# A change to a kernel

A Trainium2 kernel in raw Bass. Each change is traced through the code before it is run; then its result is given, and at the end why.

## The inputs

From the reference program:

~~~python
kernel_name = 'mk_sandwich_d2_jaxref_r8_e8e8c6'
~~~

The reference program's inputs, by name, type and shape:

~~~text
L0_attn_x: float32 [4, 512, 256]
L0_attn_W_in: float32 [1156, 256]
L0_attn_conv_w: float32 [640, 4]
L0_attn_conv_b: float32 [640]
L0_attn_A_log: float32 [4]
L0_attn_dt_bias: float32 [4]
L0_attn_D: float32 [4]
L0_attn_W_out: float32 [256, 512]
L0_ffn_W1: float32 [1024, 256]
L0_ffn_W2: float32 [256, 1024]
L0_ffn_W3: float32 [1024, 256]
L1_attn_memory: float32 [256, 128]
L1_attn_Wq: float32 [1024, 256]
L1_attn_Wk: float32 [1024, 128]
L1_attn_Wv: float32 [1024, 128]
L1_attn_Wo: float32 [256, 1024]
L1_attn_log_beta: float32 [8]
L1_attn_g_state: float32 [256]
L1_attn_b_state: float32 [256]
L1_attn_g_mem: float32 [128]
L1_attn_b_mem: float32 [128]
L1_ffn_ln1_w: float32 [256]
L1_ffn_ln2_w: float32 [256]
L1_ffn_kv_d_w: float32 [256, 64]
L1_ffn_q_d_w: float32 [256, 64]
L1_ffn_k_u_w: float32 [64, 128]
L1_ffn_v_u_w: float32 [64, 256]
L1_ffn_q_u_w: float32 [64, 128]
L1_ffn_rope_k_w: float32 [256, 128]
L1_ffn_rope_q_w: float32 [64, 128]
L1_ffn_o_w: float32 [256, 256]
L1_ffn_sh_gate: float32 [256, 128]
L1_ffn_sh_up: float32 [256, 128]
L1_ffn_sh_down: float32 [128, 256]
L1_ffn_r_gate: float32 [7, 256, 128]
L1_ffn_r_up: float32 [7, 256, 128]
L1_ffn_r_down: float32 [7, 128, 256]
L1_ffn_router_w: float32 [256, 7]
L1_ffn_router_b: float32 [7]
~~~

## The kernel

This version passes the check below. Parts that the changes do not touch are left out, as marked.

~~~python
from contextlib import ExitStack
import itertools
import numpy as np
import concourse.bass as bass
from concourse import mybir
F32 = mybir.dt.float32
BF16 = mybir.dt.bfloat16
ALU = mybir.AluOpType
ACT = mybir.ActivationFunctionType
AX = mybir.AxisListType
P = 128
B, S, D = 4, 512, 256
TPB = S // P
TILES = B * TPB
KD = D // P
# ... lines 16 to 19 left out
HID = 1024
HT = HID // P
NHM, NMEM, MD = 8, 256, 128
KN = NMEM // P
STEPS = 3
NHA, HDA, LAT = 16, 16, 64
NG = 4
# ... lines 27 to 29 left out
MASKED = -1e30
# ... lines 31 to 38 left out
def at(i, per, n):
    return i * per + n
# ... lines 41 to 44 left out
def load_block(nc, T, dram):
    with nc.Block() as block:
        @block.sync
        def _(sp):
# ... lines 49 to 58 left out
        def _(pool):
# ... lines 60 to 62 left out
def load_experts_block(nc, T, dram):
    with nc.Block() as block:
        @block.sync
        def _(sp):
            for name in LOAD_EXP:
                sp.dma_start(T[name][:], dram[name]).then_inc(T["s_exp"], 16)
def ssm_block(nc, T):
    X, ident, tri, vec, w_in, w_out = (T[n] for n in ("X", "ident", "tri", "vec", "w_in", "w_out"))
    col = lambda name: vec[:, VEC[name][0]:VEC[name][1]]
    sems = []
    with ExitStack() as ctx:
        def sb(name, shape, dt=F32):
            return ctx.enter_context(nc.sbuf_tensor(name, shape, dt))
# ... lines 76 to 78 left out
        bank = [ctx.enter_context(nc.psum_tensor(f"m_bank{i}", [P, 512], F32)) for i in range(8)]
        stats = sb("m_stats", [P, TPB, 6])
# ... lines 81 to 118 left out
        ms = sb("m_ms", [P, 1])
        ms_eps = sb("m_ms_eps", [P, 1])
        rms = sb("m_rms", [P, 1])
# ... lines 122 to 149 left out
        def _(dve):
# ... lines 151 to 282 left out
        def _(pool):
# ... lines 284 to 290 left out
            def chunks(b, more):
# ... lines 292 to 317 left out
                for t in range(TPB):
# ... lines 319 to 322 left out
                    before = t - 1 if t else None
# ... lines 324 to 344 left out
        def _(act):
# ... lines 346 to 368 left out
            def chunks(b, more):
                def chunk_inputs(t):
# ... lines 371 to 383 left out
                    act.activation(ecs[:, t % 2], bank[t % 2][0:DS, :].rearrange("p (h q) -> p h q", h=NH0),
                                   ACT.Exp).then_inc(exp_ready, 1)
                def chunk_columns(t):
# ... lines 387 to 389 left out
                    act.activation(yzT[:], bank[6][:], ACT.Copy).then_inc(yzT_ready, 1)
                chunk_inputs(0)
                chunk_inputs(1)
                for t in range(TPB):
                    act.wait_ge(yv_ready, at(b, TPB, t + 1))
                    act.activation(ysq[:], yv[:], ACT.Square, scale=float(DI) ** -0.5, accum_out=ms[:]).then_inc(ms_ready, 1)
# ... lines 396 to 409 left out
        def _(pe):
# ... lines 411 to 417 left out
            def projections(b, first):
# ... lines 419 to 424 left out
                for j in range(CJ):
                    n = P if j < NH0 else DS
                    c0 = DI + j * P if j < NH0 else 2 * DI + (j - NH0) * DS
# ... lines 428 to 512 left out
def ffn_block(nc, T):
    X, ident, w1, w3, fly, had = (T[n] for n in ("X", "ident", "w1", "w3", "fly", "had"))
    with ExitStack() as ctx:
        def sb(name, shape, dt=F32):
            return ctx.enter_context(nc.sbuf_tensor(name, shape, dt))
        def sem(name):
            return ctx.enter_context(nc.semaphore(name))
        bank = [ctx.enter_context(nc.psum_tensor(f"f_bank{i}", [P, 512], F32)) for i in range(8)]
        stats = sb("f_stats", [P, TPB, 6])
# ... lines 522 to 527 left out
        act_gate = sb("f_act_gate", [P, 2, S])
# ... lines 529 to 540 left out
        GATE, UP, ROWS, OUT = 0, 2, 4, 6
        block = ctx.enter_context(nc.Block())
        @block.gpsimd
        def _(pool):
# ... lines 545 to 575 left out
        def _(dve):
            def group(g, final):
# ... lines 578 to 584 left out
                for t in range(TPB):
# ... lines 586 to 591 left out
                    dve.tensor_tensor(X[:, g * TPB + t, :], X[:, g * TPB + t, :], onorm[:, t % 2, :],
                                      ALU.add).then_inc(x_ready, 1)
# ... lines 594 to 598 left out
        def _(act):
# ... lines 600 to 603 left out
            def group(g, final):
                for j in range(HT):
# ... lines 606 to 608 left out
                    act.activation(act_gate[:, j % 2, :], bank[GATE + j % 2][:], ACT.Silu).then_inc(gate_ready, 1)
# ... lines 610 to 612 left out
            for j in range(HT // 2):
                act.wait_ge(had_done, j + 1)
                act.activation(w2h[:, 2 * j:2 * j + 2, :], bank[j][:], ACT.Copy,
                               scale=float(HID) ** -0.5).then_inc(w2h_ready, 1)
# ... lines 617 to 622 left out
        def _(pe):
# ... lines 624 to 659 left out
def memory_weights_block(nc, T):
    memory, wq, wk, wv, wo, ident, vec, G1, G2, G3 = (T[n] for n in (
        "memory", "wq", "wk", "wv", "wo", "ident", "vec", "G1", "G2", "G3"))
    col = lambda name: vec[:, VEC[name][0]:VEC[name][1]]
    with ExitStack() as ctx:
        def sb(name, shape, dt=F32):
            return ctx.enter_context(nc.sbuf_tensor(name, shape, dt))
        def sem(name):
            return ctx.enter_context(nc.semaphore(name))
        bank = [ctx.enter_context(nc.psum_tensor(f"w_bank{i}", [P, 512], F32)) for i in range(8)]
        stats = sb("w_stats", [P, KN, 6])
# ... lines 671 to 676 left out
        KT = sb("w_KT", [P, NHM, NMEM])
        VT = sb("w_VT", [P, NHM, NMEM])
# ... lines 679 to 685 left out
        def _(dve):
# ... lines 687 to 708 left out
        def _(pool):
# ... lines 710 to 714 left out
        def _(act):
            act.activation(beta[:], col("log_beta"), ACT.Exp).then_inc(beta_ready, 1)
# ... lines 717 to 720 left out
            for j in range(NHM // 2):
                act.wait_ge(kv_done, 2 * j + 1)
                for i in range(2):
                    last = act.activation(KT[:, 2 * j + i, :], bank[2 * j][:, i * NMEM:(i + 1) * NMEM], ACT.Copy,
                                          scale=beta[:, 2 * j + i:2 * j + i + 1])
                last.then_inc(kt_ready, 1)
            for n, (G, h) in enumerate(products):
                if n % 2 == 0:
                    act.wait_ge(g_done, n + 1)
                    act.activation(G[:, h, :, :], bank[n % 8][:], ACT.Copy).then_inc(act_out, 1)
        @block.tensor
        def _(pe):
# ... lines 733 to 746 left out
            for n, (G, h) in enumerate(products):
                if n >= 8:
                    pe.wait_ge(dve_out if n % 2 else act_out, (n - 8) // 2 + 1)
                for piece in range(2):
                    lhs = (wq if G is G1 else VT)[:, h, piece * P:(piece + 1) * P]
# ... lines 752 to 759 left out
LANES = 4
# ... lines 761 to 767 left out
        self.first, self.last = self.step == 0, self.step == STEPS - 1
def memory_block(nc, T):
    X, ident, vec, G1, G2, G3 = (T[n] for n in ("X", "ident", "vec", "G1", "G2", "G3"))
    col = lambda name, k: vec[:, VEC[name][0] + k:VEC[name][0] + k + 1]
    with ExitStack() as ctx:
        def sb(name, shape, dt=F32):
            return ctx.enter_context(nc.sbuf_tensor(name, shape, dt))
        def sem(name):
            return ctx.enter_context(nc.semaphore("r_" + name))
        bank = ctx.enter_context(nc.psum_tensor("r_bank", [P, 8, 512], F32))
        SC, TB, ROWS, OUT = 0, 4, 6, 7
# ... lines 779 to 801 left out
        stats = sb("r_stats", [P, LANES, 6])
# ... lines 803 to 836 left out
        def _(dve):
            def tile_stats(a):
# ... lines 839 to 842 left out
                dve.bn_aggr(mv[:, a.lane, :], stats[:, a.lane, :]).then_inc(stats_ready, 1)
# ... lines 844 to 865 left out
            def bound(a):
# ... lines 867 to 871 left out
                dve.tensor_reduce(neg8[:, a.lane], back[:, a.lane], AX.X, ALU.max, negate=True).then_inc(bound_ready, 1)
# ... lines 873 to 886 left out
            def weights(a, *heads):
                if not a.live:
                    return
                dve.wait_ge(shift_ready[PASSES - 1], of_unit(a))
                for h in heads:
                    dve.tensor_scalar(u[a.lane][:, h, :], u[a.lane][:, h, :], shift[:, a.lane, h:h + 1], 0.0, ALU.add,
                                      ALU.max).then_inc(dve_weights, 1)
            def out_stats(a):
# ... lines 895 to 897 left out
                norm_stats(dve, bank[:, OUT, 0:D], ostats[:], omv[:]).then_inc(ostats_ready, 1)
            def out_norm(a):
# ... lines 900 to 904 left out
                dve.tensor_tensor(X[:, a.tile, :], X[:, a.tile, :], onorm[:], ALU.add).then_inc(x_ready, 1)
# ... lines 906 to 939 left out
        def _(pool):
# ... lines 941 to 971 left out
            def running_sum(a, i):
# ... lines 973 to 978 left out
                pool.tensor_tensor(to[:, a.lane, :, PAD:], src[:, a.lane, :, PAD:],
                                   src[:, a.lane, :, PAD - back_by:PAD + TOP - back_by], ALU.add).then_inc(made, 1)
# ... lines 981 to 992 left out
            def add_gap(a):
# ... lines 994 to 996 left out
                pool.tensor_tensor(room[:, a.lane], room[:, a.lane], back[:, a.lane], ALU.add).then_inc(gap_ready, 1)
            def add_room(a):
# ... lines 999 to 1001 left out
                pool.tensor_tensor(room[:, a.lane], room[:, a.lane], inv_k[:], ALU.add).then_inc(room_ready, 1)
# ... lines 1003 to 1012 left out
            def second_moment(a, k):
# ... lines 1014 to 1019 left out
                pool.tensor_tensor(s2[:, a.lane], spread[:, a.lane], meansq[:, a.lane], ALU.add).then_inc(s2_ready[k], 1)
# ... lines 1021 to 1058 left out
        def _(act):
            def tile_columns(a):
# ... lines 1061 to 1063 left out
                if a.tile >= 2:
                    before = Unit(a.m - 2 if a.tile % LANES >= 2 else a.m - 2 - LANES * (STEPS - 1))
                    act.wait_ge(scores_done, of_unit(before, NPAIR, NPAIR))
                for i in range(KD):
                    last = act.activation(xnT[:, a.tile % 2, i, :], bank[:, ROWS, i * P:(i + 1) * P], ACT.Identity,
                                          scale=col("g_state", i), bias=col("b_state", i))
# ... lines 1070 to 1087 left out
            def newton_root(a, k):
# ... lines 1089 to 1091 left out
                act.activation(root[:, a.lane], s2[:, a.lane], ACT.Sqrt, scale=1.0 / NMEM).then_inc(root_ready[k], 1)
            def weights(a, *heads):
                if not a.live:
                    return
                act.wait_ge(shift_ready[PASSES - 1], of_unit(a))
                for h in heads:
                    act.activation(u[a.lane][:, h, :], u[a.lane][:, h, :], ACT.Relu,
                                   bias=shift[:, a.lane, h:h + 1]).then_inc(act_weights, 1)
# ... lines 1100 to 1140 left out
        def _(pe):
# ... lines 1142 to 1150 left out
            def score(a, *pairs):
                if not a.live:
                    return
                for p in pairs:
# ... lines 1155 to 1160 left out
                    for h in (2 * p, 2 * p + 1):
                        for i in range(2):
                            lhs = xnT[:, a.tile % 2, i, :] if a.first else wT[:, a.lane, h, i, :]
                            last = pe.matmul(scores[:, h, :], lhs, (G1 if a.first else G2)[:, h, i, :], start=i == 0, stop=i == 1)
                    last.then_inc(scores_done, 1)
            def transpose(a, *pairs):
                if not a.live:
                    return
                for p in pairs:
                    pe.wait_ge(dve_weights, of_unit(a, len(DVE_HEADS), sum(h <= 2 * p + 1 for h in DVE_HEADS)))
                    if any(h // 2 == p for h in ACT_HEADS):
                        pe.wait_ge(act_weights, of_unit(a, len(ACT_HEADS), sum(h <= 2 * p + 1 for h in ACT_HEADS)))
                    if a.m * NPAIR + p >= 2:
                        pe.wait_ge(wT_ready, of_unit(a, NPAIR, p - 1))
                    for i in range(4):
                        h, piece = 2 * p + i // KN, i % KN
# ... lines 1177 to 1179 left out
            def output(a, *pairs):
                if not (a.live and a.last):
                    return
                for p in pairs:
# ... lines 1184 to 1186 left out
                    for i in range(4):
                        h, piece = 2 * p + i // KN, i % KN
# ... lines 1189 to 1201 left out
def experts_block(nc, T, out):
    X, ident, vec = T["X"], T["ident"], T["vec"]
    kvq_d, k_pe, q_pe, q_rot, rk_pe, rk_rot = (T[n] for n in ("kvq_d", "k_pe", "q_pe", "q_rot", "rk_pe", "rk_rot"))
    cos_t, sin_t, v_u, o_w = (T[n] for n in ("cos_t", "sin_t", "v_u", "o_w"))
    router, before = T["router"], T["before"]
    gate, up, down = T["gate"], T["up"], T["down"]
# ... lines 1208 to 1223 stand in the diff
        def sem(name):
# ... lines 1225 to 1231 stand in the diff
        var = sb("e_var", [P, TPB])
        rms = sb("e_rms", [P, TPB])
        omv = sb("e_omv", [P, TPB, 2])
        orstd = sb("e_orstd", [P, TPB])
        x0 = sb("e_x0", [P, TPB, D])
        h_rows = sb("e_h_rows", [P, TPB, D])
        xr = sb("e_xr", [P, TPB, D])
        xT = sb("e_xT", [P, KD, S])
        hT = sb("e_hT", [P, KD, S])
        kvT = sb("e_kvT", [LAT + 1, S])
        qdT = sb("e_qdT", [LAT, S])
        part_a = sb("e_part_a", [P, 2, S])
# ... lines 1244 to 1257 stand in the diff
        AOT = sb("e_AOT", [P, KD, S])
        ms = sb("e_ms", [P, TPB])
        r3 = sb("e_r3", [P, TPB])
        logits = sb("e_logits", [P, TPB, NR])
        expl = sb("e_expl", [P, TPB, NR])
        prob = sb("e_prob", [P, TPB, NR])
        above = sb("e_above", [P, TPB, NR, NR])
        tie = sb("e_tie", [P, TPB, NR, NR])
# ... lines 1266 to 1275 stand in the diff
        block = ctx.enter_context(nc.Block())
        def keys(kb):
# ... lines 1278 to 1284 stand in the diff
        def _(dve):
# ... lines 1286 to 1294 stand in the diff
                dve.drain()
                for t in range(TPB):
                    last = dve.bn_aggr(mv[:, t, :], stats[:, t, :])
                last.then_inc(R["stats"], 1)
            def rms_rows(b):
                dve.wait_ge(R["rms"], at(b, 1, 1))
                for t in range(TPB):
                    last = dve.tensor_scalar(xr[:, t, :], X[:, b * TPB + t, :], mv[:, t, 0:1], rms[:, t:t + 1],
                                             ALU.subtract, ALU.mult)
                last.then_inc(R["xr"], 1)
# ... lines 1305 to 1308 left out
            def latent(b):
                dve.wait_ge(R["lat_done"], at(b, 2, 2))
                dve.tensor_copy(qdT[:], bank[5][0:LAT, :]).then_inc(R["qd"], 1)
            def rope(b, n):
                scale = float(HDA) ** -0.5 if n % 2 else 1.0
                dve.wait_ge(R["a_done"], at(b, 2 * NG, n + 1))
                if n >= 2:
                    dve.wait_ge(R["kq"], at(b, 2 * NG, n - 1))
                dve.scalar_tensor_tensor(part_a[:, n % 2, :], bank[6], scale, cos_t[:], ALU.mult, ALU.mult)
# ... lines 1318 to 1335 stand in the diff
                dve.reciprocal(den[:], o[:, :, :, HDA:HA])
                dve.drain()
                dve.tensor_tensor(AO[:, :, g * 4 * HDA:(g + 1) * 4 * HDA].rearrange("p i (j c) -> p i j c", j=4),
# ... lines 1339 to 1348 stand in the diff
                rms_rows(b)
                normed_rows(b)
                latent(b)
                for n in range(2 * NG):
                    rope(b, n)
                first_max(b)
            def route(b):
                dve.wait_ge(R["logits_done"], at(b, 1, 1))
                rb = vec[:, VEC["router_b"][0]:VEC["router_b"][1]]
                dve.tensor_tensor(logits[:], bank[4][:, 0:TPB * NR].rearrange("p (t e) -> p t e", e=NR),
                                  rb.unsqueeze(1).to_broadcast([P, TPB, NR]), ALU.add).then_inc(R["logits"], 1)
# ... lines 1360 to 1384 left out
            def combine(b, e):
                for t in range(TPB):
# ... lines 1387 to 1389 left out
                    last = dve.scalar_tensor_tensor(h_rows[:, t, :], bank[4 + t // 2][:, t % 2 * D:(t % 2 + 1) * D], share,
                                                    h_rows[:, t, :], ALU.mult, ALU.add)
                    if t % 2:
                        last.then_inc(R["acc"], 1)
            def body(b, more):
# ... lines 1395 to 1404 stand in the diff
                if more:
                    rms_rows(b + 1)
                    latent(b + 1)
                divide(b, NG - 1)
                for t in range(TPB):
                    if t % 2 == 0:
                        dve.wait_ge(R["proj_done"], at(b, 2, t // 2 + 1))
                    dve.tensor_tensor(h_rows[:, t, :], x0[:, t, :], bank[4 + t // 2][:, t % 2 * D:(t % 2 + 1) * D],
                                      ALU.add).then_inc(R["h"], 1)
                if more:
                    dve.wait_ge(R["xT_in_psum"], at(b + 1, 1, 1))
# ... lines 1416 to 1424 left out
                for e in range(NEXP):
                    dve.wait_ge(R["up_done"], at(b, NEXP, e + 1))
                    dve.wait_ge(R["act_gate"], at(b, NEXP, e + 1))
# ... lines 1428 to 1453 left out
        def _(sp):
            x_dram = out.rearrange("b (t p) d -> p b t d", p=P)
            for b in range(B):
                sp.wait_ge(R["x_out"], b + 1)
                sp.dma_start(x_dram[:, b], X[:, b * TPB:(b + 1) * TPB, :]).then_inc(T["s_out"], 16)
        @block.gpsimd
        def _(pool):
            eps, half_neg = T["eps"][:, 0:TPB], T["half_neg"][:, 0:TPB]
            def first_norms(b):
                pool.wait_ge(R["stats"], at(b, 1, 1))
                pool.tensor_tensor(var[:], mv[:, :, 1], eps, ALU.add)
                pool.drain()
                pool.tensor_tensor(rstd[:], var[:], half_neg, ALU.pow)
                pool.drain()
                pool.tensor_tensor(var[:], rstd[:], rstd[:], ALU.mult)
                pool.drain()
                pool.tensor_tensor(var[:], var[:], mv[:, :, 1], ALU.mult)
                pool.drain()
                pool.tensor_tensor(var[:], var[:], eps, ALU.add)
                pool.drain()
                pool.tensor_tensor(rms[:], var[:], half_neg, ALU.pow)
                pool.drain()
                pool.tensor_tensor(rms[:], rms[:], rstd[:], ALU.mult).then_inc(R["rms"], 1)
            def add_parts(b):
                for n in range(2 * NG):
                    pool.wait_ge(R["parts"], at(b, 2 * NG, n + 1))
                    pool.tensor_tensor((QT if n % 2 else KT)[:, n // 2, :], part_a[:, n % 2, :], part_b[:, n % 2, :],
# ... lines 1481 to 1499 stand in the diff
                pool.tensor_tensor(r3[:], var[:], half_neg, ALU.pow).then_inc(R["r3"], 1)
                if more:
                    add_parts(b + 1)
                pool.wait_ge(R["ostats"], at(b, 1, 1))
                pool.tensor_tensor(var[:], omv[:, :, 1], eps, ALU.add)
# ... lines 1505 to 1508 left out
        def _(act):
            def columns(b):
                act.wait_ge(R["xT_in_psum"], at(b, 1, 1))
                for k in range(KD):
                    last = act.activation(xT[:, k, :], bank[2 + k], ACT.Copy, scale=col("ln1_w", k))
                last.then_inc(R["xT"], 1)
            def latent(b):
                act.wait_ge(R["lat_done"], at(b, 2, 1))
# ... lines 1517 to 1567 stand in the diff
                    latent(b + 1)
                for n in range(2):
                    act.wait_ge(R["aot_in_psum"], at(b, 2, n + 1))
                    for t in (2 * n, 2 * n + 1):
                        last = act.activation(AOT[:, :, t * P:(t + 1) * P],
                                              bank[n][:, t % 2 * D:(t % 2 + 1) * D].rearrange("p (k q) -> p k q", k=KD),
                                              ACT.Copy)
                    last.then_inc(R["aot"], 1)
                for t in range(TPB):
                    act.wait_ge(R["h"], at(b, TPB, t + 1))
                    act.activation(AO[:, t, :], h_rows[:, t, :], ACT.Square, scale=float(D) ** -0.5,
                                   accum_out=ms[:, t:t + 1]).then_inc(R["ms"], 1)
# ... lines 1580 to 1582 left out
                for k in range(KD):
                    last = act.activation(hT[:, k, :], bank[2 + k], ACT.Copy, scale=col("ln2_w", k))
                last.then_inc(R["hT"], 1)
                act.wait_ge(R["logits"], at(b, 1, 1))
                act.activation(expl[:], logits[:], ACT.Exp, scale=-1.0).then_inc(R["expl"], 1)
                for e in range(NEXP):
                    act.wait_ge(R["gate_done"], at(b, NEXP, e + 1))
# ... lines 1590 to 1604 stand in the diff
                        last = pe.transpose(bank[2 + k][:, t * P:(t + 1) * P], xr[:, t, k * P:(k + 1) * P], ident[:])
                return last
            def columns(b):
                pe.wait_ge(R["xr"], at(b, 1, 1))
                to_columns().then_inc(R["xT_in_psum"], 1)
            def latents(b):
                pe.wait_ge(R["xT"], at(b, 1, 1))
                for n in range(2):
# ... lines 1613 to 1615 left out
                    last.then_inc(R["lat_done"], 1)
            def values(b):
                pe.wait_ge(R["kv"], at(b, 1, 1))
                for n in range(2):
# ... lines 1620 to 1622 left out
                    last.then_inc(R["v_done"], 1)
            def keys_or_queries(b, n):
                gs = slice(n // 2 * P, (n // 2 + 1) * P)
                if n == 0:
                    pe.wait_ge(R["qd"], at(b, 1, 1))
                else:
                    pe.wait_ge(R["parts"], at(b, 2 * NG, n))
                if n % 2 == 0:
                    pe.matmul(bank[6], k_pe[:, gs], kvT[:], start=True, stop=False)
                    for k in range(KD):
                        last = pe.matmul(bank[6], rk_pe[:, k, gs], xT[:, k, :], start=False, stop=k == KD - 1)
                    last.then_inc(R["a_done"], 1)
                    for k in range(KD):
                        last = pe.matmul(bank[7], rk_rot[:, k, gs], xT[:, k, :], start=k == 0, stop=k == KD - 1)
                else:
# ... lines 1638 to 1690 stand in the diff
                    last = pe.transpose(bank[ROWS][:, i * P:(i + 1) * P], OT[:, i * P:(i + 1) * P], ident[:])
                last.then_inc(R["o_rows"], 1)
# ... lines 1693 to 1700 stand in the diff
                latents(b)
                values(b)
                for n in range(2 * NG):
                    keys_or_queries(b, n)
                first_max(b)
            def expert_down(b, e):
                pe.wait_ge(R["hidden"], at(b, NEXP, e + 1))
                for t in range(TPB):
                    if e and t % 2 == 0:
                        pe.wait_ge(R["acc"], at(b, NEXP * 2, (e - 1) * 2 + t // 2 + 1))
                    last = pe.matmul(bank[4 + t // 2][:, t % 2 * D:(t % 2 + 1) * D],
                                     hidden[:, e % 2, t * P:(t + 1) * P], down[:, e, :], start=True, stop=True)
                    if t % 2:
# ... lines 1714 to 1733 stand in the diff
                if more:
                    latents(b + 1)
                pe.wait_ge(R["ao"], at(b, NG, NG))
                for n in range(2):
                    for t in (2 * n, 2 * n + 1):
                        for k in range(KD):
                            c0 = (t % 2 * KD + k) * P
                            last = pe.transpose(bank[n][:, c0:c0 + P], AO[:, t, k * P:(k + 1) * P], ident[:])
                    last.then_inc(R["aot_in_psum"], 1)
                if more:
                    pe.wait_ge(R["kv"], at(b + 1, 1, 1))
                    pe.wait_ge(R["qd"], at(b + 1, 1, 1))
# ... lines 1746 to 1783 left out
                if more:
                    first_max(b + 1)
                    pe.wait_ge(R["acc"], at(b, NEXP * 2, NEXP * 2))
            turns(pe, front, body)
LOAD_SSM = ("vec", "ident", "tri", "w_in", "w_out")
# ... lines 1789 to 1795 stand in the diff
    def place(ctx, names):
        for name in names:
            T[name] = ctx.enter_context(nc.sbuf_tensor(name, list(shapes[name]), F32))
    with ExitStack() as keep:
        for name in ("s_x", "s_ssm", "s_ffn", "s_mem", "s_moe", "s_exp", "s_out"):
            T[name] = keep.enter_context(nc.semaphore(name))
        T["X"] = keep.enter_context(nc.sbuf_tensor("X", [P, TILES, D], F32))
# ... lines 1803 to 1807 left out
        for name, at0, width in zip(LOAD_MEM, itertools.accumulate(widths, initial=0), widths):
            view = T["mem_arena"][:, at0:at0 + width]
            T[name] = view.rearrange("p (a b) -> p a b", a=shapes[name][1]) if len(shapes[name]) == 3 else view
        with ExitStack() as layer0:
            place(layer0, ("w_in", "w_out") + LOAD_FFN)
            T["fly"] = layer0.enter_context(nc.sbuf_tensor("fly", [P, HT, D], F32))
# ... lines 1814 to 1830 left out
        with nc.Block() as block:
            @block.sync
            def _(sp):
                if upto < 4:
                    for b in range(B):
                        sp.dma_start(out.rearrange("b (t p) d -> p b t d", p=P)[:, b],
                                     T["X"][:, b * TPB:(b + 1) * TPB, :]).then_inc(T["s_out"], 16)
                sp.wait_ge(T["s_out"], 16 * B)
# ... lines 1839 to 1841 left out
def rows(a, parts=P):
    return np.ascontiguousarray(a.reshape(-1, parts, a.shape[-1]).transpose(1, 0, 2))
def shape_constants():
    f = np.float32
    ident = np.eye(P, dtype=f)
# ... lines 1847 to 1856 left out
    for j in range(4):
        o = 32 * j
        cos_t[o:o + rd] = 1.0
        cos_t[o + HDA] = 1.0
        cos_t[o + rd:o + rd + 4] = cos
        cos_t[o + rd + 4:o + HDA] = cos
        sin_t[o + rd:o + rd + 4] = -sin
        sin_t[o + rd + 4:o + HDA] = sin
# ... lines 1865 to 1873 stand in the diff
    out = {}
    out["x"] = np.ascontiguousarray(g("L0_attn_x").reshape(TILES, P, D).transpose(1, 0, 2))
    vec = np.zeros((P, NVEC), np.float32)
    def put(name, a):
        vec[0:a.shape[0], VEC[name][0]:VEC[name][1]] = a
    rep = lambda a: np.repeat(a[None], P, axis=0)
# ... lines 1880 to 1883 left out
    for j in range(CJ):
        c0, n = (j * P, P) if j < NH0 else (DI + (j - NH0) * DS, DS)
# ... lines 1886 to 1904 left out
    def pad_heads(w, first, swap=False):
# ... lines 1906 to 1948 left out
~~~

## The check

Each version is built for the chip and then run in the instruction-level simulator with its race detector on. The run must end, and the outputs must be finite and agree with the reference within bounds. A version can fail by a data race, a semaphore race, a deadlock, NaN or inf, wrong values, a read of memory that it has not written, or a refusal by the build. The simulator fills memory that was never written with NaN and refuses most reads of bytes that still belong to an earlier tile.

## Change 1, to the kernel above

~~~diff
--- before.py
+++ after.py
@@ -1208,16 +1208,10 @@
     col = lambda name, k: vec[:, VEC[name][0] + k:VEC[name][0] + k + 1]
     HA = HDA + 1
     SLOT = 32
-    PIECES = [(i, pair) for i in reversed(range(TPB)) for pair in range(2)]
-    NP = len(PIECES)
-    FILLS = []
-    for j in (0, 2):
-        FILLS += [[(j, 0, 0)], [(j, 1, 0), (j, 3, 3 * P)], [(j, 2, 0), (j + 1, 2, 2 * P)],
-                  [(j + 1, 1, 0), (j + 1, 3, 3 * P)], [(j + 1, 0, 0)]]
-    NF = len(FILLS)
-    LAST_FILL = [max(n for n, f in enumerate(FILLS) if any(j == e[0] for e in f)) + 1 for j in range(4)]
-    FIRST_FILL = [min(n for n, f in enumerate(FILLS) if any(j == e[0] for e in f)) for j in range(4)]
-    SLOTS = 3
+    LOOKS = [[(3, 0)], [(2, 0), (0, 3 * P)], [(1, 0)]]
+    NL = 4 * len(LOOKS)
+    WAVES = [[(0, 0)], [(1, 0), (3, 3 * P)], [(2, 0)]]
+    NW = len(WAVES)
     with ExitStack() as ctx:
         def sb(name, shape, dt=F32):
             return ctx.enter_context(nc.sbuf_tensor(name, shape, dt))
@@ -1225,7 +1219,7 @@
             return ctx.enter_context(nc.semaphore(name))
         banks = ctx.enter_context(nc.psum_tensor("e_banks", [P, 8, 512], F32))
         bank = [banks[:, i, :] for i in range(8)]
-        FILL, VALUES, ROWS = 4, 6, 7
+        LOOK, WAVE, VALUES, ROWS = 0, 2, 6, 7
         stats = sb("e_stats", [P, TPB, 6])
         mv = sb("e_mv", [P, TPB, 2])
         rstd = sb("e_rstd", [P, TPB])
@@ -1244,14 +1238,11 @@
         part_b = sb("e_part_b", [P, 2, S])
         KT = sb("e_KT", [P, NG, S])
         QT = sb("e_QT", [P, NG, S])
-        V = sb("e_V", [P, TPB, NHA, P])
-        ident_b = sb("e_ident_b", [P, P], BF16)
-        mask_q = sb("e_mask_q", [P, P], BF16)
-        mask_k = sb("e_mask_k", [P, P], BF16)
+        V = sb("e_V", [P, TPB, NHA, SLOT])
         NM = sb("e_NM", [P, TPB, 4, SLOT])
-        QP = sb("e_QP", [P, 4, S])
-        QA = sb("e_QA", [P, 4, S])
-        PT = sb("e_PT", [P, SLOTS, S])
+        seen = sb("e_seen", [P, 2, S])
+        QA = sb("e_QA", [P, 2, S])
+        PT = [sb(f"e_PT{w}", [P, 4, S if w < 2 else 2 * P]) for w in range(NW)]
         OT = sb("e_OT", [P, S])
         den = sb("e_den", [P, TPB, 4, 1])
         AO = sb("e_AO", [P, TPB, D])
@@ -1266,10 +1257,10 @@
         rank = sb("e_rank", [P, TPB, NR])
         w = sb("e_w", [P, TPB, NR])
         wsum = sb("e_wsum", [P, TPB, 1])
-        act_gate = PT[:, 0:2, :]
+        act_gate = PT[0][:, 0:2, :]
         hidden = AOT
-        names = ("setup", "zeros", "stats", "rms", "xr", "xT_in_psum", "xT", "lat_done", "kv", "qd", "a_done", "b_done", "parts",
-                 "kq", "v_done", "v", "qp", "piece", "max", "nm_done", "qa", "fill", "pt", "pv_done", "ot", "o_rows", "ao",
+        names = ("zeros", "stats", "rms", "xr", "xT_in_psum", "xT", "lat_done", "kv", "qd", "a_done", "b_done", "parts",
+                 "kq", "v_done", "v", "look", "max", "nm_done", "qa", "wave", "pt", "causal", "pv_done", "ot", "o_rows", "ao",
                  "aot_in_psum", "aot", "proj_done", "h", "ms", "r3", "hn", "hT_in_psum", "hT", "logits_done", "logits",
                  "expl", "gate_done", "up_done", "act_gate", "hidden", "down_done", "acc", "ostats", "orstd", "x_out")
         R = {n: sem("e_" + n) for n in names}
@@ -1278,7 +1269,7 @@
             return (TPB - kb) * P
         def turns(eng, front, body):
             front(0)
-            with eng.Fori(0, B - 1) as b:
+            for b in range(B - 1):
                 body(b, True)
             body(B - 1, False)
         @block.vector
@@ -1286,9 +1277,6 @@
             dve.memset(NM[:], 0.0)
             dve.memset(kvT[LAT:LAT + 1, :], 1.0)
             dve.wait_ge(T["s_moe"], 16 * len(LOAD_MOE))
-            dve.tensor_copy(ident_b[:], ident[:])
-            dve.tensor_copy(mask_q[:], T["mask_q"][:])
-            dve.tensor_copy(mask_k[:], T["mask_k"][:]).then_inc(R["setup"], 1)
             def row_stats(b):
                 for t in range(TPB):
                     dve.bn_stats(stats[:, t, :], X[:, b * TPB + t, :])
@@ -1318,18 +1306,18 @@
                 dve.wait_ge(R["b_done"], at(b, 2 * NG, n + 1))
                 dve.scalar_tensor_tensor(part_b[:, n % 2, :], bank[7], scale, sin_t[:], ALU.mult,
                                          ALU.mult).then_inc(R["parts"], 1)
-            def take_max(b, g, m):
-                i, pair = PIECES[m]
-                dve.wait_ge(R["piece"], at(b, NG * NP, g * NP + m + 1))
-                dve.tensor_reduce(NM[:, i, 2 * pair:2 * pair + 2, HDA], banks[:, 2 * pair:2 * pair + 2, 0:(i + 1) * P],
-                                  AX.X, ALU.max, negate=True).then_inc(R["max"], 1)
+            def take_max(b, g, n):
+                dve.wait_ge(R["look"], at(b, NG * NL, g * NL + n + 1))
+                j = n % 4
+                for i, c0 in LOOKS[n // 4]:
+                    width = (i + 1) * P
+                    last = dve.tensor_tensor_reduce(out=seen[:, n % 2, c0:c0 + width], in0=bank[LOOK + n % 2][:, c0:c0 + width],
+                                                    in1=T["mask_q"][:, S - width:], scale=-1.0, scalar=-MASKED,
+                                                    op0=ALU.add, op1=ALU.min, accum_out=NM[:, i, j, HDA:HA])
+                last.then_inc(R["max"], 1)
             def augment(b, g):
                 dve.wait_ge(R["nm_done"], at(b, NG, g + 1))
-                for j in range(4):
-                    if g:
-                        dve.wait_ge(R["fill"], at(b, NG * NF, (g - 1) * NF + LAST_FILL[j]))
-                    hp = slice(SLOT * j, SLOT * (j + 1))
-                    dve.tensor_tensor(QA[hp, j, :], bank[ROWS][hp, :], QT[hp, g, :], ALU.add).then_inc(R["qa"], 1)
+                dve.tensor_tensor(QA[:, g % 2, :], bank[ROWS], QT[:, g, :], ALU.add).then_inc(R["qa"], 1)
             def divide(b, g):
                 dve.wait_ge(R["o_rows"], at(b, NG, g + 1))
                 o = bank[ROWS].rearrange("p (i j c) -> p i j c", i=TPB, j=4)
@@ -1339,10 +1327,8 @@
                                   o[:, :, :, 0:HDA], den[:].to_broadcast([P, TPB, 4, HDA]),
                                   ALU.mult).then_inc(R["ao"], 1)
             def first_max(b):
-                for m in range(NP):
-                    take_max(b, 0, m)
-                if isinstance(b, int) and b == 0:
-                    dve.wait_ge(R["zeros"], 2)
+                for n in range(NL):
+                    take_max(b, 0, n)
                 augment(b, 0)
             def front(b):
                 row_stats(b)
@@ -1395,10 +1381,10 @@
                 for g in range(NG):
                     if more and g == 2:
                         row_stats(b + 1)
-                    for n in range(NP):
+                    for n in range(NL):
                         if g + 1 < NG:
                             take_max(b, g + 1, n)
-                        if n == 2 and g:
+                        if n == NL // 2 and g:
                             divide(b, g - 1)
                     if g + 1 < NG:
                         augment(b, g + 1)
@@ -1481,19 +1467,24 @@
                                        ALU.add).then_inc(R["kq"], 1)
             def front(b):
                 first_norms(b)
-                for t in range(TPB):
-                    pool.memset(V[:, t, :, :], 0.0)
+                pool.memset(V[:], 0.0)
+                pool.memset(ms[:], 0.0)
                 pool.drain()
-                for j in range(4):
-                    last = pool.memset(V[:, :, j::4, SLOT * j + HDA:SLOT * j + HA], 1.0)
-                last.then_inc(R["zeros"], 1)
-                pool.memset(ms[:], 0.0)
-                pool.memset(QP[:], 0.0)
-                pool.memset(QA[:], 0.0).then_inc(R["zeros"], 1)
+                pool.memset(V[:, :, :, HDA:HA], 1.0).then_inc(R["zeros"], 1)
                 add_parts(b)
+            def causal(b, g, w):
+                pool.wait_ge(R["pt"], at(b, NG * NW, g * NW + w + 1))
+                for _, c0 in WAVES[w]:
+                    diagonal = PT[w][:, :, c0:c0 + P]
+                    last = pool.affine_select(diagonal, diagonal, [[0, 4], [1, P]], ALU.is_ge, 0.0, base=0,
+                                              channel_multiplier=-1)
+                last.then_inc(R["causal"], 1)
             def body(b, more):
-                if more:
-                    first_norms(b + 1)
+                for g in range(NG):
+                    for w in range(NW):
+                        causal(b, g, w)
+                    if more and g == 2:
+                        first_norms(b + 1)
                 pool.wait_ge(R["ms"], at(b, TPB, TPB))
                 pool.tensor_tensor(var[:], ms[:], eps, ALU.add)
                 pool.drain()
@@ -1517,51 +1508,34 @@
                 act.activation(kvT[0:LAT, :], bank[4][0:LAT, :], ACT.Copy).then_inc(R["kv"], 1)
             def values(b):
                 if isinstance(b, int) and b == 0:
-                    act.wait_ge(R["setup"], 1)
                     act.wait_ge(R["zeros"], 1)
                 for n in range(2):
                     act.wait_ge(R["v_done"], at(b, 2, n + 1))
-                    v = bank[n].rearrange("p (t g j c) -> p t g j c", t=2, j=4, c=HDA)
                     for t in range(2):
-                        for j in range(4):
-                            last = act.activation(V[:, 2 * n + t, j::4, SLOT * j:SLOT * j + HDA], v[:, t, :, j, :],
-                                                  ACT.Copy)
+                        last = act.activation(V[:, 2 * n + t, :, 0:HDA],
+                                              bank[n][:, t * D:(t + 1) * D].rearrange("p (h c) -> p h c", c=HDA), ACT.Copy)
                     last.then_inc(R["v"], 1)
             def front(b):
                 columns(b)
                 latent(b)
                 values(b)
-                act.wait_ge(R["zeros"], 2)
-                pad_queries(b, 0)
-                pad_queries(b, 1)
-            def pad_queries(b, g):
-                if g == 0:
-                    act.wait_ge(R["kq"], at(b, 2 * NG, 2))
-                else:
-                    act.wait_ge(R["piece"], at(b, NG * NP, g * NP))
-                for j in range(4):
-                    hp = slice(SLOT * j, SLOT * (j + 1))
-                    last = act.activation(QP[hp, j, :], QT[hp, g, :], ACT.Copy)
-                last.then_inc(R["qp"], 1)
-            def weights(b, f):
-                act.wait_ge(R["fill"], at(b, NG * NF, f + 1))
-                if f >= SLOTS:
-                    act.wait_ge(R["pv_done"], at(b, NG * NF, f + 1 - SLOTS))
-                width = sum(keys(kb) for _, kb, _ in FILLS[f % NF])
-                act.activation(PT[:, f % SLOTS, 0:width], bank[FILL + f % 2][:, 0:width], ACT.Exp).then_inc(R["pt"], 1)
+            def weights(b, g, w):
+                act.wait_ge(R["wave"], at(b, NG * NW, g * NW + w + 1))
+                if g:
+                    act.wait_ge(R["pv_done"], at(b, NG * NW, (g - 1) * NW + w + 1))
+                width = PT[w].shape[2]
+                act.activation(PT[w][:], banks[:, WAVE:WAVE + 4, 0:width], ACT.Exp).then_inc(R["pt"], 1)
             def group_values(b, g):
-                act.wait_ge(R["pv_done"], at(b, NG * NF, (g + 1) * NF))
+                act.wait_ge(R["pv_done"], at(b, NG * NW, (g + 1) * NW))
                 if g:
                     act.wait_ge(R["o_rows"], at(b, NG, g))
                 act.activation(OT[:], bank[VALUES], ACT.Copy).then_inc(R["ot"], 1)
             def body(b, more):
                 for g in range(NG):
-                    for n in range(NF):
-                        weights(b, g * NF + n)
-                        if n == 0 and g:
+                    for w in range(NW):
+                        weights(b, g, w)
+                        if w == 0 and g:
                             group_values(b, g - 1)
-                        if n == NP and g + 2 < NG:
-                            pad_queries(b, g + 2)
                 group_values(b, NG - 1)
                 if more:
                     columns(b + 1)
@@ -1590,15 +1564,11 @@
                     if e >= 2:
                         act.wait_ge(R["hidden"], at(b, NEXP, e - 1))
                     act.activation(act_gate[:, e % 2, :], bank[e % 2], ACT.Silu).then_inc(R["act_gate"], 1)
-                if more:
-                    pad_queries(b + 1, 0)
-                    pad_queries(b + 1, 1)
             turns(act, front, body)
         @block.tensor
         def _(pe):
             pe.wait_ge(T["s_moe"], 16 * len(LOAD_MOE))
             pe.wait_ge(T["s_exp"], 16 * len(LOAD_EXP))
-            pe.wait_ge(R["setup"], 1)
             def to_columns():
                 for k in range(KD):
                     for t in range(TPB):
@@ -1638,53 +1608,45 @@
                     pe.matmul(bank[6], q_pe[:, gs], qdT[:], start=True, stop=True).then_inc(R["a_done"], 1)
                     last = pe.matmul(bank[7], q_rot[:, gs], qdT[:], start=True, stop=True)
                 last.then_inc(R["b_done"], 1)
-            def piece(b, g, m):
-                i, pair = PIECES[m]
-                if m == 0:
-                    pe.wait_ge(R["qp"], at(b, NG, g + 1))
-                if m >= 2 or g:
-                    pe.wait_ge(R["max"], at(b, NG * NP, g * NP + m - 1))
-                queries = slice(i * P, (i + 1) * P)
-                for j in (2 * pair, 2 * pair + 1):
-                    if i:
-                        pe.matmul(bank[j][:, 0:i * P], QP[:, j, queries], KT[:, g, 0:i * P], start=True, stop=True)
-                    pe.matmul(bank[j][:, queries], QP[:, j, queries], KT[:, g, queries], start=True, stop=False)
-                    last = pe.matmul(bank[j][:, queries], ident_b[:], mask_q[:], start=False, stop=True)
-                last.then_inc(R["piece"], 1)
+            def look(b, g, n):
+                j = n % 4
+                hp = slice(SLOT * j, SLOT * (j + 1))
+                if n >= 2 or g:
+                    pe.wait_ge(R["max"], at(b, NG * NL, g * NL + n - 1))
+                for i, c0 in LOOKS[n // 4]:
+                    last = pe.matmul(bank[LOOK + n % 2][:, c0:c0 + (i + 1) * P], QT[hp, g, i * P:(i + 1) * P],
+                                     KT[hp, g, 0:(i + 1) * P], start=True, stop=True)
+                last.then_inc(R["look"], 1)
             def max_to_rows(b, g):
-                pe.wait_ge(R["max"], at(b, NG * NP, (g + 1) * NP))
+                pe.wait_ge(R["max"], at(b, NG * NL, (g + 1) * NL))
                 if g >= 2:
                     pe.wait_ge(R["ao"], at(b, NG, g - 1))
                 for i in range(TPB):
                     last = pe.transpose(bank[ROWS][:, i * P:(i + 1) * P], NM[:, i, :, :], ident[:])
                 last.then_inc(R["nm_done"], 1)
-            def fill(b, g, n):
-                f = g * NF + n
-                if n in FIRST_FILL:
-                    pe.wait_ge(R["qa"], at(b, 4 * NG, 4 * g + FIRST_FILL.index(n) + 1))
-                if f >= 2:
-                    pe.wait_ge(R["pt"], at(b, NG * NF, f - 1))
-                for j, kb, c0 in FILLS[n]:
-                    lhs = KT[:, g, kb * P:(kb + 1) * P]
-                    o = bank[FILL + f % 2]
-                    if kb + 1 < TPB:
-                        pe.matmul(o[:, c0 + P:c0 + keys(kb)], lhs, QA[:, j, (kb + 1) * P:], start=True, stop=True)
-                    pe.matmul(o[:, c0:c0 + P], lhs, QA[:, j, kb * P:(kb + 1) * P], start=True, stop=False)
-                    last = pe.matmul(o[:, c0:c0 + P], ident_b[:], mask_k[:], start=False, stop=True)
-                last.then_inc(R["fill"], 1)
-            def weigh(b, g, n):
-                f = g * NF + n
-                pe.wait_ge(R["pt"], at(b, NG * NF, f + 1))
-                if n == 0 and g:
+            def wave(b, g, w):
+                pe.wait_ge(R["qa"], at(b, NG, g + 1))
+                if g or w:
+                    pe.wait_ge(R["pt"], at(b, NG * NW, g * NW + w))
+                for kb, c0 in WAVES[w]:
+                    for j in range(4):
+                        hp = slice(SLOT * j, SLOT * (j + 1))
+                        last = pe.matmul(bank[WAVE + j][:, c0:c0 + keys(kb)], KT[hp, g, kb * P:(kb + 1) * P],
+                                         QA[hp, g % 2, kb * P:], start=True, stop=True)
+                last.then_inc(R["wave"], 1)
+            def weigh(b, g, w):
+                pe.wait_ge(R["causal"], at(b, NG * NW, g * NW + w + 1))
+                if w == 0 and g:
                     pe.wait_ge(R["ot"], at(b, NG, g))
-                for j, kb, c0 in FILLS[n]:
-                    last = pe.matmul(bank[VALUES][:, kb * P:], V[:, kb, 4 * g + j, :],
-                                     PT[:, f % SLOTS, c0:c0 + keys(kb)], start=n == 0, stop=n == NF - 1)
+                for kb, c0 in WAVES[w]:
+                    for j in range(4):
+                        last = pe.matmul(bank[VALUES][SLOT * j:SLOT * (j + 1), kb * P:], V[:, kb, 4 * g + j, :],
+                                         PT[w][:, j, c0:c0 + keys(kb)], start=w == 0, stop=w == NW - 1)
                 last.then_inc(R["pv_done"], 1)
             def values_to_rows(b, g):
                 pe.wait_ge(R["ot"], at(b, NG, g + 1))
                 if g + 1 < NG:
-                    pe.wait_ge(R["qa"], at(b, 4 * NG, 4 * (g + 2)))
+                    pe.wait_ge(R["qa"], at(b, NG, g + 2))
                 else:
                     pe.wait_ge(R["ao"], at(b, NG, g))
                 for i in range(TPB):
@@ -1693,8 +1655,8 @@
             def first_max(b):
                 pe.wait_ge(R["kq"], at(b, 2 * NG, 2 * NG))
                 pe.wait_ge(R["v"], at(b, 2, 2))
-                for m in range(NP):
-                    piece(b, 0, m)
+                for n in range(NL):
+                    look(b, 0, n)
                 max_to_rows(b, 0)
             def front(b):
                 columns(b)
@@ -1714,20 +1676,28 @@
                         last.then_inc(R["down_done"], 1)
             def body(b, more):
                 for g in range(NG):
-                    for n in range(NF):
-                        fill(b, g, n)
-                        if n:
-                            weigh(b, g, n - 1)
-                        elif g:
-                            weigh(b, g - 1, NF - 1)
-                        if n == 2 and g:
-                            values_to_rows(b, g - 1)
-                        if g + 1 < NG:
-                            if n < NP:
-                                piece(b, g + 1, n)
-                            elif n == NP:
-                                max_to_rows(b, g + 1)
-                weigh(b, NG - 1, NF - 1)
+                    ahead = g + 1 < NG
+                    def looks(first, count):
+                        if ahead:
+                            for n in range(first, first + count):
+                                look(b, g + 1, n)
+                    wave(b, g, 0)
+                    if g:
+                        weigh(b, g - 1, 2)
+                    looks(0, 4)
+                    wave(b, g, 1)
+                    if g:
+                        values_to_rows(b, g - 1)
+                    looks(4, 2)
+                    weigh(b, g, 0)
+                    looks(6, 2)
+                    wave(b, g, 2)
+                    looks(8, 2)
+                    weigh(b, g, 1)
+                    looks(10, 2)
+                    if ahead:
+                        max_to_rows(b, g + 1)
+                weigh(b, NG - 1, 2)
                 if more:
                     columns(b + 1)
                 values_to_rows(b, NG - 1)
@@ -1789,7 +1759,7 @@
 LOAD_FFN = ("w1", "w3", "w2", "had")
 LOAD_MEM = ("memory", "wq", "wk", "wv", "wo")
 LOAD_MOE = ("kvq_d", "k_pe", "q_pe", "q_rot", "rk_pe", "rk_rot", "cos_t", "sin_t", "v_u", "o_w",
-            "router", "before", "mask_q", "mask_k")
+            "router", "before", "mask_q")
 LOAD_EXP = ("gate", "up", "down")
 def program(nc, dram, shapes, out, upto=4):
     T = {}
@@ -1865,9 +1835,10 @@
     before = np.zeros((P, NR, NEXP), f)
     for e in range(NR):
         before[:, e, 0:e] = 1.0
-    mask_q = np.where(np.arange(P)[:, None] >= np.arange(P)[None], 0.0, MASKED).astype(f)
+    mask_q = np.zeros((P, S), f)
+    mask_q[:, S - P:] = np.where(np.arange(P)[:, None] >= np.arange(P)[None], 0.0, MASKED)
     return {"ident": ident, "tri": tri, "had": had, "cos_t": cos_t, "sin_t": sin_t,
-            "before": before, "mask_q": mask_q, "mask_k": np.ascontiguousarray(mask_q.T)}
+            "before": before, "mask_q": mask_q}
 def lay_out(i):
     f = {k: np.asarray(v) for k, v in i.items()}
     g = lambda n: f[n]
~~~

### Trace

1. The diff, hunk by hunk.
- Constants: `PIECES`/`FILLS`/`SLOTS` replaced by `LOOKS` (NL = 12) and `WAVES` (NW = 3).
- Banks: `LOOK, WAVE, VALUES, ROWS = 0, 2, 6, 7`; looks use banks 0-1, waves banks 2-5.
- Buffers: `V` shrinks to [P, 4, 16, 32]; `QP` and the bf16 masks go; new `seen`, `QA` [P, 2, S], three `PT` tensors.
- `act_gate` aliases `PT[0]`; semaphores `setup`, `qp`, `piece`, `fill` go; `look`, `wave`, `causal` come.
- `turns`: `Fori` becomes a Python loop.
- DVE: setup copies removed; `take_max` uses `tensor_tensor_reduce` into `NM`; `augment` is one add; the `zeros` wait goes; `divide` moves to n == 6.
- Pool: new memsets of `V`, `ms`; new `causal` with `affine_select` on `PT[w]`.
- ACT: `values` writes `V[..., 0:HDA]`; `pad_queries` and the `setup` wait go; `weights` reads four banks.
- PE: `look`, `wave`, `weigh`, new body order; `setup` wait gone.
- `mask_k` is no longer loaded; `mask_q` becomes [P, S].

2. Space. `V` falls from 4·16·128·4 = 32768 to 8192 bytes, `QP` (8192) goes, `QA` falls to 4096. `PT` rises from 6144 to 8192 + 8192 + 4096 = 20480, `seen` adds 4096, `mask_q` adds 1536. The net for `experts_block` is a fall, so space there closes.

3. Counts. `look` and `max` rise 48 per batch, `wave`, `pt`, `causal`, `pv_done` 12, `qa` 4. `values_to_rows` waits `qa` for g + 2, which `augment(b, g + 1)` supplies. Unrolling keeps the same cumulative `at` values.

4. Coverage of `LOOKS`. Row 0: i = 3, columns 0:512. Row 1: i = 2 at 0:384 and i = 0 at 384:512. Row 2: i = 1 at 0:256. Each (i, j) is written once. `mask_q[:, S - width:]` puts the triangle on the last 128 columns, the diagonal block. The minimum of −(score + mask) is −max, as `negate=True` gave before. `T["mask_q"]` is read after `dve.wait_ge(T["s_moe"], ...)`.

5. Do looks from different row tiles meet in one bank? `look` n uses partitions 32·(n % 4) and bank n % 2. Looks 0 and 2 share bank 0 from rows 0 and 64. The Trainium skill, "PSUM — Partial Sum Buffer", warns that different row tiles must not write one bank together. Look 2 waits `max` ≥ 1, which follows look 0 through `R["look"]`. For g = 1, n = 0 the wait is 11, the reduce of look 10, also bank 0. That closes it.

6. Waves. Bank 2 + j is written only from row tile j. `wave(b, g, w)` waits `pt` ≥ g·3 + w, the Exp of the previous wave. Does the Exp read unwritten columns? Wave 0 writes 0:512, wave 1 writes 0:384 and 384:512, wave 2 writes 0:256 and `PT[2]` is 256 wide. All are written.

7. `weigh` accumulation in bank 6. Each j writes its own quadrant. At w = 0 `start=True` covers 0:512; w = 1 adds at 128: and 384:; w = 2 adds at 256:. The same page states that groups in different quadrants of one bank are independent, so the sums hold. `V[:, kb, h, :]` has ones at column 16, so the denominator lands at c = HDA as `divide` expects. `affine_select` keeps q − p ≥ 0, that is query ≥ key. It runs after the Exp, so a future key of the diagonal block can overflow to inf in `PT` if its score exceeds the row maximum by about 88; this depends on data not printed.

8. Deadlock? PE in g = 1: `wave(1,0)` needs `qa` 2, made after `max_to_rows(1)` at the end of g = 0. `values_to_rows(b, 0)` needs `ot` 1; ACT gives it after `weights(1,0)` once `pv_done` = 3, from `weigh(0,2)`. DVE `divide(0)` follows `take_max(2, 6)`, which needs look 6; look 6 waits only on the reduce of look 4, and `values_to_rows` precedes it. Pool `first_norms(b+1)` after g = 2 needs `row_stats(b+1)`, issued at the start of DVE g = 2. No cycle forms.

9. `QA[:, g % 2]` rewrite. `augment(g)` waits `nm_done`, from `max_to_rows(g)`, issued after every wave of g − 2. The page cited states that matmuls complete in program order, so those reads are finished. `PT[w]` rewrite waits `pv_done` of the previous group's same wave, which follows `causal`.

10. `NM`, first read. `dve.memset(NM[:], 0.0)` is covered by the later DVE increments that lead to `max`. Rewriting `NM` in `take_max(g+1, 0)` follows `augment(g)` on DVE, which waited `nm_done`.

11. `seen`, on DVE. In row 1 the two writes are disjoint. `seen[:, 0]` is written at n = 0 and again at n = 2; PE look 2 waited `max` ≥ 1 and DVE waits `look` ≥ 3, so they are ordered. Across groups: n = 10 and the next n = 0 are chained by the wait of 11. For `first_max(b+1)` the chain runs through `kq`, long after.

12. Removed waits. `act.wait_ge(R["zeros"], 2)` covered `pool.memset(ms[:])`. That memset now precedes the drain and the `zeros` increment, and ACT waits `zeros` ≥ 1. `setup` carried `dve.memset(kvT[LAT:LAT + 1, :], 1.0)` to PE. Is it still ordered? PE's `columns(0)` waits `xr`, incremented by DVE after `dve.drain()` in `row_stats`. That wait closes it. ACT writes only `kvT[0:LAT]`.

13. Cross-batch banks. `wave(b+1, 0, 0)` has no `pt` wait and writes banks 2-5. Banks 4-5 are released by `pe.wait_ge(R["acc"], ...)` at the end of the body. Banks 2-3 were read by the `hT` copy, and the gate matmuls must follow `hT`; whether up projections use them is in lines left out. `first_max(b+1)` used banks 0-3 before, now 0-1, a subset. Within the body, `columns(b+1)` writes banks 2-3 after `weigh(b, 3, 2)`, which waited `causal` 12 and so the last Exp. `latents(b+1)` writes banks 4-5 later still. `act_gate` in `PT[0]` is written on ACT after `group_values(b, 3)` waited `pv_done` 12; the next batch's Exp into `PT[0]` follows `acc`, hence the DVE reads of `act_gate`.

14. Operand legality. `look` and `wave` slice fp32 operands at partition 96 for j = 3, and `weigh` writes PSUM from partition 96. The Trainium skill, "TensorE: Matmul & The Clock Gate", lists 0/32/64/96 as tile positions matching the operands' start partitions; it also mentions a hardware bug in quadrant 3 of the `xbus_sel` table without saying what a build does. `tensor_tensor_reduce` has one PSUM input and one SBUF input, which is allowed; the Trainium skill does not say whether add with min and an accumulator is accepted. `affine_select` touches SBUF only.

15. Weighing. No printed line shows a fault certain on every schedule. The riskiest new access is the wave's write to banks 2-5 against the four-bank Exp, closed by `pe.wait_ge(R["pt"], at(b, NG * NW, g * NW + w))` and, across batches, by the `acc` wait. The open risks are a build refusal of a new instruction form, first in time, then an overflow in the unmasked Exp. The forecast is a pass.

Verdict before the run: it passes the check (chance of passing: 57 in 100).

### Result

The version passed the check. It also gave the right result on a Trainium2 chip.

## Why change 1 passed

A near version failed with a data race:

~~~text
RaceCondition: Single-core race (core 0)
WRITE(e_seen) without proper synchronization with prior op WRITE(e_seen) which is DVE instruction #2593, but this WRITE is only synchronized with DVE instructions through #2592.
Prior Instruction I-15461 : DVE TENSOR_TENSOR_REDUCE_ADD_MIN wait:S[e_look]>=1 out=[dt.float32@e_seen_set:[[512, 128], [1, 512]], dt.float32@e_NM_set+400:[[512, 128], [1, 1]]] in=[dt.float32@e_banks_set:[[4096, 128], [1, 512]], dt.float32@mask_q_set:[[512, 128], [1, 512]], 1000000000000000000000000000000, -1] isa_opcode=174 verify=True op_name=TENSOR_TENSOR_REDUCE_ADD_MIN rd1_en=True subdim=0 shape=CustomDveShape.TTSS imm2=0.0 row=1 perf_max=0 stateful=False 
[cut]
~~~

From that version to this one:

~~~diff
--- before.py
+++ after.py
@@ -1241,5 +1241,5 @@
         V = sb("e_V", [P, TPB, NHA, SLOT])
         NM = sb("e_NM", [P, TPB, 4, SLOT])
-        seen = sb("e_seen", [P, S])
+        seen = sb("e_seen", [P, 2, S])
         QA = sb("e_QA", [P, 2, S])
         PT = [sb(f"e_PT{w}", [P, 4, S if w < 2 else 2 * P]) for w in range(NW)]
@@ -1312,5 +1312,5 @@
                 for i, c0 in LOOKS[n // 4]:
                     width = (i + 1) * P
-                    last = dve.tensor_tensor_reduce(out=seen[:, 0:width], in0=bank[LOOK + n % 2][:, c0:c0 + width],
+                    last = dve.tensor_tensor_reduce(out=seen[:, n % 2, c0:c0 + width], in0=bank[LOOK + n % 2][:, c0:c0 + width],
                                                     in1=T["mask_q"][:, S - width:], scale=-1.0, scalar=-MASKED,
                                                     op0=ALU.add, op1=ALU.min, accum_out=NM[:, i, j, HDA:HA])
~~~

The weak place is `seen`, the throwaway output of the new `tensor_tensor_reduce` in `take_max`. Only `accum_out` is used, but each reduce still writes `seen` on DVE. The rule comes from the message: two DVE writes to the same bytes must be synchronized, and queue order does not count; a semaphore chain through the earlier write does it, and the kernel elsewhere uses a drain.

In the near version every reduce wrote `seen[:, 0:width]`. The prior instruction waits `e_look` ≥ 1 and writes 512 columns, so it is n = 0 of batch 0; its `e_NM` offset 400 is 3·128 + 16, that is i = 3, j = 0, column `HDA`. The later write is cut from the message, but only n = 1 fits: every later look stands on PE behind a wait for `max` ≥ 1 and so follows reduce 0. `look` waits on `max` only `if n >= 2 or g`, so look 1 carries no news of reduce 0. Where the wait is made, it reaches only the reduce two back, never the neighbour.

`seen[:, n % 2, c0:c0 + width]` closes this. Neighbouring reduces use different halves. Reduce n + 2 waits on look n + 2, which waited `g * NL + n - 1` on `max` with its own n, the count that reduce n completes. The `c0` offset keeps the two writes of `[(2, 0), (0, 3 * P)]` apart, at 0:384 and 384:512. Nothing printed reads `seen`, so harm from the near version on a chip is doubtful (not run).

The trace in hindsight. Step 11 decided it: it checked the disjoint writes of row 1 and the chain from `max` ≥ 1 through look 2 to `look` ≥ 3, which the near version lacked for neighbouring reduces. Step 13 left the use of banks 2-3 by the up projections to left-out lines, and took the DVE reads of `act_gate` from them. The result settles step 14: the build accepted add with min and an accumulator, and partition 96 gave right values on the chip. It settles the Exp overflow of step 7 for these inputs alone.

To carry over. When a change adds an instruction kept only for its accumulator, trace its discarded output like any other buffer: for each pair of writes to the same bytes on one engine, find the semaphore chain or drain, starting with the first trips where a wait is skipped.
